# A change to a kernel

A Trainium2 kernel in Tile. Each change is traced through the code before it is run; then its result is given, and at the end why.

## The reference

~~~python
import numpy as np
import jax
import jax.numpy as jnp
def _softmax(x, axis=-1):
    return jax.nn.softmax(x, axis=axis)
def _gelu(x):
    return jax.nn.gelu(x, approximate=True)
def _silu(x):
    return jax.nn.silu(x)
def _sigmoid(x):
    return jax.nn.sigmoid(x)
def _layernorm(x, axis=-1, eps=1e-05):
    m = jnp.mean(x, axis=axis, keepdims=True)
    v = jnp.var(x, axis=axis, keepdims=True)
    return (x - m) / jnp.sqrt(v + eps)
def _scatter_add(tgt, idx, src, axis=0):
    return tgt.at[idx].add(src)
def _segment_sum(src, seg, n):
    return jax.ops.segment_sum(src, seg, n)
kernel_name = 'mk_prb_d1_jaxref_r8_6bbae1'
def setup_inputs(seed: int=0):
    np.random.seed(seed)
    _w = jnp.asarray
    def _L0_attn_setup():
        import jax, jax.numpy as jnp
        import numpy as np
        B, S, E = (4, 128, 128)
        H = 16
        D = E // H
        key = jax.random.key(seed)
        kx, kq, kk, kv, ko = jax.random.split(key, 5)
        scale = 1.0 / np.sqrt(2.0 * E)
        return {'x': jax.random.normal(kx, (B, S, E), dtype=jnp.float32), 'Wq': jax.random.normal(kq, (E, E), dtype=jnp.float32) * scale, 'Wk': jax.random.normal(kk, (E, E), dtype=jnp.float32) * scale, 'Wv': jax.random.normal(kv, (E, E), dtype=jnp.float32) * scale, 'Wo': jax.random.normal(ko, (E, E), dtype=jnp.float32) * scale}
    _L0_attn_in = _L0_attn_setup()
    def _L0_ffn_setup():
        import jax, jax.numpy as jnp
        import numpy as np
        S, B, H = (256, 1, 128)
        N_HEADS = 16
        HEAD_DIM = H // N_HEADS
        E, K, F = (8, 2, 256)
        EPS = 1e-05
        def layernorm(x, w, b):
            mu = jnp.mean(x, axis=-1, keepdims=True)
            var = jnp.mean(jnp.square(x - mu), axis=-1, keepdims=True)
            return (x - mu) * jax.lax.rsqrt(var + EPS) * w + b
        key = jax.random.key(seed)
        ks = jax.random.split(key, 8)
        std = 0.02
        return {'x': jax.random.normal(ks[0], (S, B, H), dtype=jnp.float32), 'ln1_w': jnp.ones((H,), jnp.float32), 'ln1_b': jnp.zeros((H,), jnp.float32), 'in_proj_w': jax.random.normal(ks[1], (3 * H, H), jnp.float32) * std, 'in_proj_b': jnp.zeros((3 * H,), jnp.float32), 'out_proj_w': jax.random.normal(ks[2], (H, H), jnp.float32) * std, 'out_proj_b': jnp.zeros((H,), jnp.float32), 'ln2_w': jnp.ones((H,), jnp.float32), 'ln2_b': jnp.zeros((H,), jnp.float32), 'router_w': jax.random.normal(ks[3], (E, H), jnp.float32) * std, 'w1': jax.random.normal(ks[4], (E, H, F), jnp.float32) * std, 'w2': jax.random.normal(ks[5], (E, F, H), jnp.float32) * std}
    _L0_ffn_in = _L0_ffn_setup()
    _d = {'L0_attn_x': _L0_attn_in['x'], 'L0_attn_Wq': _L0_attn_in['Wq'], 'L0_attn_Wk': _L0_attn_in['Wk'], 'L0_attn_Wv': _L0_attn_in['Wv'], 'L0_attn_Wo': _L0_attn_in['Wo'], 'L0_ffn_ln1_w': _L0_ffn_in['ln1_w'], 'L0_ffn_ln1_b': _L0_ffn_in['ln1_b'], 'L0_ffn_in_proj_w': _L0_ffn_in['in_proj_w'], 'L0_ffn_in_proj_b': _L0_ffn_in['in_proj_b'], 'L0_ffn_out_proj_w': _L0_ffn_in['out_proj_w'], 'L0_ffn_out_proj_b': _L0_ffn_in['out_proj_b'], 'L0_ffn_ln2_w': _L0_ffn_in['ln2_w'], 'L0_ffn_ln2_b': _L0_ffn_in['ln2_b'], 'L0_ffn_router_w': _L0_ffn_in['router_w'], 'L0_ffn_w1': _L0_ffn_in['w1'], 'L0_ffn_w2': _L0_ffn_in['w2']}
    _x0 = _d['L0_attn_x']
    _d['L0_attn_x'] = jax.random.normal(jax.random.fold_in(jax.random.key(seed), 1), (32, 256, 128), dtype=_x0.dtype)
    del _x0
    return _d
def reference(L0_attn_x, L0_attn_Wq, L0_attn_Wk, L0_attn_Wv, L0_attn_Wo, L0_ffn_ln1_w, L0_ffn_ln1_b, L0_ffn_in_proj_w, L0_ffn_in_proj_b, L0_ffn_out_proj_w, L0_ffn_out_proj_b, L0_ffn_ln2_w, L0_ffn_ln2_b, L0_ffn_router_w, L0_ffn_w1, L0_ffn_w2):
    def _L0_attn_ref(x, Wq, Wk, Wv, Wo):
        import jax, jax.numpy as jnp
        import numpy as np
        B, S, E = (4, 128, 128)
        H = 16
        D = E // H
        b, s, e = x.shape
        def split_heads(t):
            return t.reshape(b, s, H, D).transpose(0, 2, 1, 3)
        q = split_heads(x @ Wq)
        k = split_heads(x @ Wk)
        v = split_heads(x @ Wv)
        qc = q - q.mean(axis=-1, keepdims=True)
        kc = k - k.mean(axis=-1, keepdims=True)
        cov = jnp.einsum('bhsd,bhtd->bhst', qc, kc) / D
        q_var = jnp.var(q, axis=-1, ddof=1)
        k_var = jnp.var(k, axis=-1, ddof=1)
        var_comp = q_var[..., :, None] * k_var[..., None, :] / D
        scores = cov + var_comp
        attn = jax.nn.softmax(scores, axis=-1)
        out = jnp.einsum('bhst,bhtd->bhsd', attn, v)
        out = out.transpose(0, 2, 1, 3).reshape(b, s, e)
        return out @ Wo
    def _L0_ffn_ref(x, ln1_w, ln1_b, in_proj_w, in_proj_b, out_proj_w, out_proj_b, ln2_w, ln2_b, router_w, w1, w2):
        import jax, jax.numpy as jnp
        import numpy as np
        S, B, H = (256, 1, 128)
        N_HEADS = 16
        HEAD_DIM = H // N_HEADS
        E, K, F = (8, 2, 256)
        EPS = 1e-05
        def layernorm(x, w, b):
            mu = jnp.mean(x, axis=-1, keepdims=True)
            var = jnp.mean(jnp.square(x - mu), axis=-1, keepdims=True)
            return (x - mu) * jax.lax.rsqrt(var + EPS) * w + b
        s, b, h = x.shape
        hn = layernorm(x, ln1_w, ln1_b)
        qkv = hn @ in_proj_w.T + in_proj_b
        q, k, v = jnp.split(qkv, 3, axis=-1)
        q = q.reshape(s, b, N_HEADS, HEAD_DIM)
        k = k.reshape(s, b, N_HEADS, HEAD_DIM)
        v = v.reshape(s, b, N_HEADS, HEAD_DIM)
        scores = jnp.einsum('sbnd,tbnd->bnst', q, k) / np.sqrt(HEAD_DIM)
        causal = jnp.tril(jnp.ones((s, s), bool))
        scores = jnp.where(causal[None, None], scores, -jnp.inf)
        probs = jax.nn.softmax(scores, axis=-1)
        attn = jnp.einsum('bnst,tbnd->sbnd', probs, v).reshape(s, b, h)
        attn = attn @ out_proj_w.T + out_proj_b
        x1 = x + attn
        hn2 = layernorm(x1, ln2_w, ln2_b).reshape(s * b, h)
        logits = hn2 @ router_w.T
        rp = jax.nn.softmax(logits, axis=-1)
        topw, topi = jax.lax.top_k(rp, K)
        gates = jnp.sum(jax.nn.one_hot(topi, E, dtype=hn2.dtype) * topw[..., None], axis=1)
        hmid = jax.nn.gelu(jnp.einsum('th,ehf->tef', hn2, w1), approximate=False)
        y = jnp.einsum('tef,efh->th', hmid * gates[:, :, None], w2)
        return x1 + y.reshape(s, b, h)
    x = L0_attn_x
    xn = _layernorm(x, axis=-1)
    x = x + _L0_attn_ref(xn, L0_attn_Wq, L0_attn_Wk, L0_attn_Wv, L0_attn_Wo) + _L0_ffn_ref(xn, L0_ffn_ln1_w, L0_ffn_ln1_b, L0_ffn_in_proj_w, L0_ffn_in_proj_b, L0_ffn_out_proj_w, L0_ffn_out_proj_b, L0_ffn_ln2_w, L0_ffn_ln2_b, L0_ffn_router_w, L0_ffn_w1, L0_ffn_w2)
    return x
_drawn_inputs = setup_inputs
def setup_inputs(seed=0):
    import zlib
    import numpy as np
    out = dict(_drawn_inputs(seed))
    spreads = {'L0_ffn_ln1_w': (1.0, 0.6),
     'L0_ffn_ln1_b': (0.0, 0.8),
     'L0_ffn_in_proj_b': (0.0, 0.643),
     'L0_ffn_out_proj_b': (0.0, 0.1),
     'L0_ffn_ln2_w': (1.0, 0.6),
     'L0_ffn_ln2_b': (0.0, 0.8)}
    factors = {'L0_attn_Wq': 8.0,
     'L0_attn_Wk': 8.0,
     'L0_attn_Wv': 3.477,
     'L0_attn_Wo': 3.471,
     'L0_ffn_in_proj_w': 5.426,
     'L0_ffn_out_proj_w': 3.585,
     'L0_ffn_router_w': 8.0,
     'L0_ffn_w1': 8.0,
     'L0_ffn_w2': 8.0}
    for name, (base, spread) in spreads.items():
        noise = np.random.default_rng([zlib.crc32(name.encode()), seed]).standard_normal(out[name].shape)
        drawn = base * np.exp(spread * noise) if base else spread * noise
        out[name] = jnp.asarray(drawn.astype(out[name].dtype))
    for name, factor in factors.items():
        out[name] = (out[name] * factor).astype(out[name].dtype)
    return out
~~~

## The kernel

This version passes the check below. Parts that the changes do not touch are left out, as marked.

~~~python
import math
from contextlib import ExitStack
import numpy as np
import concourse.bass as bass
# ... lines 5 to 11 stand in the diff
PSUM = bass.MemoryType.PSUM
P = 128
NB = 32
SEQ = 256
# ... lines 16 to 21 stand in the diff
C_PAD = C_ID + P
C_VAR = C_PAD + 2 * P
C_ONE9 = C_VAR + P
C_HALF = C_ONE9 + 1
C_M4 = C_HALF + 2
# ... lines 27 to 33 stand in the diff
    for n in range(NH):
        g, m = n // 2 % 2, n // 4 * 2 + n % 2
        for d in range(HD):
            c[8 * n:8 * n + 8, C_PAD + g * P + 16 * m + d] -= 1.0 / HD
            c[8 * n + d, C_PAD + g * P + 16 * m + d] += 1.0
    for m in range(8):
        c[16 * m:16 * m + 8, C_VAR + 16 * m + 8] = 1.0 / (HD - 1)
        c[16 * m + 9, C_ONE9] = 1.0
    p = np.arange(P)
    c[p, C_HALF + (p // 16) % 2] = 1.0
    c[p, C_M4 + (p // 8) % 4] = 1.0
# ... lines 45 to 50 stand in the diff
    ctx: ExitStack,
    tc: tile.TileContext,
    x: bass.AP,
    Wq: bass.AP,
    Wk: bass.AP,
    Wv: bass.AP,
    Wo: bass.AP,
    ln1_w: bass.AP,
    ln1_b: bass.AP,
    in_proj_w: bass.AP,
    in_proj_b: bass.AP,
    out_proj_w: bass.AP,
    out_proj_b: bass.AP,
    ln2_w: bass.AP,
    ln2_b: bass.AP,
    router_w: bass.AP,
    w1: bass.AP,
    w2: bass.AP,
    consts: bass.AP,
    out: bass.AP,
):
# ... lines 72 to 78 stand in the diff
    ident = cst[:, C_ID:C_ID + P]
    cpad = cst[:, C_PAD:C_PAD + 2 * P]
    cvar = cst[:, C_VAR:C_VAR + P]
    one9 = cst[:, C_ONE9:C_ONE9 + 1]
    half = cst[:, C_HALF:C_HALF + 2]
    maskv = cst[:, C_MV:C_MV + P]
# ... lines 85 to 93 stand in the diff
    nc.gpsimd.dma_start(vec[:, 4:7], in_proj_b.rearrange("(t p) -> p t", p=P))
    l1w, l1b, l2w, l2b = (vec[:, n:n + 1] for n in range(4))
    bq, bk, bv = (vec[:, n:n + 1] for n in range(4, 7))
    bout = cp.tile([P, P], F32, name="bout")
    nc.gpsimd.dma_start(bout, out_proj_b.partition_broadcast(P))
    bk4 = cp.tile([P, 4], F32, name="bk4")
    nc.vector.tensor_scalar(bk4, cst[:, C_M4:C_M4 + 4], bk, None, ALU.mult)
    one9s = cp.tile([P, 2], F32, name="one9s")
# ... lines 102 to 109 stand in the diff
    outT = cp.tile([P, P], F32, name="outT")
    rT = cp.tile([P, NE], F32, name="rT")
    wqk = cp.tile([P, 2, 2, P], F32, name="wqk")
    with tc.tile_pool(name="ld", bufs=1) as ld, tc.tile_pool(name="pld", bufs=2, space=PSUM) as pld:
        ipw = ld.tile([P, 3, P], F32, name="ipw")
        nc.scalar.dma_start(ipw, in_proj_w.rearrange("(t p) e -> p t e", p=P))
        opw = ld.tile([P, P], F32, name="opw")
        nc.scalar.dma_start(opw, out_proj_w)
        rw = ld.tile([NE, P], F32, name="rw")
        nc.scalar.dma_start(rw, router_w)
        qkw = ld.tile([P, 2, P], F32, name="qkw")
        nc.scalar.dma_start(qkw[:, 0, :], Wq)
        nc.scalar.dma_start(qkw[:, 1, :], Wk)
        nc.scalar.dma_start(wv, Wv)
        nc.scalar.dma_start(wo, Wo)
        pt = pld.tile([P, 4, P], F32, tag="pt", name="pt0")
        for n in range(3):
            nc.tensor.transpose(pt[:, n, :], ipw[:, n, :], ident)
        nc.tensor.transpose(pt[:, 3, :], opw, ident)
        nc.vector.tensor_copy(inT, pt[:, 0:3, :])
        nc.vector.tensor_copy(outT, pt[:, 3, :])
        pt = pld.tile([P, 4, P], F32, tag="pt", name="pt1")
        nc.tensor.transpose(pt[:, 0, :], qkw[:, 0, :], ident)
        nc.tensor.transpose(pt[:, 1, :], qkw[:, 1, :], ident)
        nc.tensor.transpose(pt[:, 2, 0:NE], rw, ident[0:NE, 0:NE])
        qkT = ld.tile([P, 2, P], F32, name="qkT")
        nc.vector.tensor_copy(qkT, pt[:, 0:2, :])
        nc.vector.tensor_copy(rT, pt[:, 2, 0:NE])
        for n in range(2):
            pw = pld.tile([P, 2 * P], F32, tag="pt", name=f"pw{n}")
            nc.tensor.matmul(pw, qkT[:, n, :], cpad, start=True, stop=True)
            nc.vector.tensor_copy(wqk[:, n].rearrange("p g m -> p (g m)"), pw)
    def norm_stats(pool, src, tag, i):
        st = pool.tile([P, 4, 6], F32, tag="st", name=f"st{tag}{i}")
        mv = pool.tile([P, 4, 2], F32, tag="mv", name=f"mv{tag}{i}")
        for k in range(4):
            nc.vector.bn_stats(st[:, k, :], src[:, k, :])
            nc.vector.bn_aggr(mv[:, k, :], st[:, k, :])
        rs = pool.tile([P, 4, 1], F32, tag="rs", name=f"rs{tag}{i}")
        nc.gpsimd.tensor_scalar(rs, mv[:, :, 1:2], EPS, None, ALU.add)
        nc.gpsimd.tensor_tensor(rs, rs, mhalf, ALU.pow)
        return mv, rs
    def normalise(dst, src, mv, rs):
        for k in range(4):
            nc.vector.tensor_scalar(
                dst[:, k, :], src[:, k, :], mv[:, k, 0:1], rs[:, k, :], ALU.subtract, ALU.mult
            )
    with tc.tile_pool(name="a2", bufs=2) as a2, tc.tile_pool(
        name="pm", bufs=4, space=PSUM
    ) as pm, tc.tile_pool(name="psc", bufs=2, space=PSUM) as psc:
        def transposed(src, tag, i):
            pt = pm.tile([P, 4, P], F32, tag="pm", name=f"pt{tag}{i}")
            for k in range(4):
                nc.tensor.transpose(pt[:, k, :], src[:, k, :], ident)
            return pt.rearrange("p k t -> p (k t)")
        def load(i):
            xt = a2.tile([P, 4, P], F32, tag="xt", name=f"xt{i}", bufs=3)
            for c in range(4):
                nc.sync.dma_start(xt[32 * c:32 * c + 32], xv[i, c])
            return xt
        def front(i, xt):
            mv, rs = norm_stats(a2, xt, "a", i)
            xn = a2.tile([P, 4, P], F32, tag="xn", name=f"xn{i}")
            normalise(xn, xt, mv, rs)
            nc.scalar.copy(xnT[:, i, :], transposed(xn, "a", i))
            mv, rs = norm_stats(a2, xn, "b", i)
            zn = a2.tile([P, 4, P], F32, tag="zn", name=f"zn{i}", bufs=1)
            normalise(zn, xn, mv, rs)
            hT = a2.tile([P, 512], F32, tag="hT", name=f"hT{i}", bufs=1)
            nc.scalar.activation(hT, transposed(zn, "b", i), AF.Identity, bias=l1b, scale=l1w)
            nc.gpsimd.tensor_tensor(xn, xn, bout.unsqueeze(1).to_broadcast([P, 4, P]), ALU.add)
            pq = pm.tile([P, 512], F32, tag="pm", name=f"pq{i}")
            nc.tensor.matmul(pq, inT[:, 0, :], hT, start=True, stop=True)
            qT = a2.tile([P, 512], F32, tag="qT", name=f"qT{i}")
            nc.scalar.activation(qT, pq, AF.Identity, bias=bq, scale=1.0)
            pk = pm.tile([P, 512], F32, tag="pm", name=f"pk{i}")
            nc.tensor.matmul(pk, inT[:, 1, :], hT, start=True, stop=True)
            kb = a2.tile([P, 4, 512], F32, tag="kb", name=f"kb{i}")
            for j in range(4):
                m = cst[:, C_M4 + j:C_M4 + j + 1]
                if j % 2:
                    nc.scalar.activation(kb[:, j, :], pk, AF.Identity, bias=bk4[:, j:j + 1], scale=m)
                else:
                    nc.vector.tensor_scalar(kb[:, j, :], pk, bk, m, ALU.add, ALU.mult)
            vb = a2.tile([P, 4, 4, P], F32, tag="vb", name=f"vb{i}")
            for k in range(4):
                pv = pm.tile([P, 4, P], F32, tag="pm", name=f"pv{i}_{k}")
                hr = a2.tile([P, 4, 4, 32], F32, tag="hr", name=f"hr{i}_{k}")
                nc.scalar.copy(
# ... lines 199 to 201 left out
                    .unsqueeze(2)
                    .to_broadcast([P, 4, 4, 32]),
# ... lines 204 to 212 left out
                nc.vector.tensor_tensor(
                    vb[:, k], pv, maskv.unsqueeze(1).to_broadcast([P, 4, P]), ALU.mult
                )
            return xn, qT, kb, vb
        def attention(i, qT, kb, vb):
            po = pm.tile([P, 4, P], F32, tag="pm", name=f"po{i}")
            for gp in range(2):
                sc = psc.tile([P, 2, 4, P], F32, tag="sc", name=f"sc{i}_{gp}")
                for k in range(4):
                    for gi in range(2):
                        r = 32 * (2 * gp + gi)
                        for c in range(4):
                            o = k * P + 32 * c
                            nc.tensor.matmul(
                                sc[32 * c:32 * c + 32, gi, k, :],
                                qT[r:r + 32, o:o + 32],
                                kb[r:r + 32, :, o:o + 32],
                                start=True,
                                stop=True,
                            )
                s1 = a2.tile([P, 32, 32], F32, tag="s1", name=f"s1{i}_{gp}")
                nc.vector.tensor_tensor(
                    s1,
                    sc.rearrange("p g k (j t) -> p (g k j) t", t=32),
                    causal.unsqueeze(1).to_broadcast([P, 32, 32]),
                    ALU.add,
                )
                mx = a2.tile([P, 32, 1], F32, tag="mx", name=f"mx{i}_{gp}")
                nc.vector.tensor_reduce(mx, s1, AX.X, ALU.max)
                nc.vector.tensor_tensor(s1, s1, mx.to_broadcast([P, 32, 32]), ALU.subtract)
                pr = a2.tile([P, 32, 32], F32, tag="pr", name=f"pr{i}_{gp}")
                nc.scalar.activation(pr, s1, AF.Exp, scale=1.0 / math.sqrt(HD))
                sm = a2.tile([P, 32, 1], F32, tag="sm", name=f"sm{i}_{gp}")
                nc.vector.tensor_reduce(sm, pr, AX.X, ALU.add)
                nc.vector.reciprocal(sm, sm)
                nc.vector.tensor_tensor(pr, pr, sm.to_broadcast([P, 32, 32]), ALU.mult)
                prf = pr.rearrange("p (g k j) t -> p g k (j t)", g=2, k=4)
                for gi in range(2):
                    g = 2 * gp + gi
                    pT = a2.tile([P, 512], F32, tag="pT", name=f"pT{i}_{g}")
                    nc.scalar.copy(pT, transposed(prf[:, gi], f"p{g}_", i))
                    for k in range(4):
                        for c in range(4):
                            o = k * P + 32 * c
                            nc.tensor.matmul(
                                po[32 * g:32 * g + 32, k, 32 * c:32 * c + 32],
                                vb[:, k, c, 32 * g:32 * g + 32],
                                pT[:, o:o + 32],
                                start=True,
                                stop=True,
                            )
# ... lines 264 to 280 stand in the diff
                nc.tensor.matmul(px[:, k, :], oT[:, k, :], outT, start=True, stop=True)
# ... lines 282 to 314 stand in the diff
            xn, qT, kb, vb = made.pop(i)
            oT = attention(i, qT, kb, vb)
            back(i, xts.pop(i), xn, oT)
# ... lines 318 to 325 stand in the diff
    ) as pb:
        NV = 3
        vaugs = []
        for n in range(NV):
            va = b1.tile([P, 2, NH, 32], F32, tag=f"va{n}", name=f"va{n}")
            nc.gpsimd.memset(va, 0.0)
            for h in range(2):
                nc.gpsimd.memset(
                    va.rearrange("p i (m h) d -> p (i m) h d", h=2)[:, :, h, 16 + h:17 + h], 1.0
                )
            vaugs.append(va)
        mts = []
        for n in range(2):
            mt = b1.tile([P, 2, P], F32, tag=f"mt{n}", name=f"mt{n}")
# ... lines 340 to 349 stand in the diff
                nc.tensor.matmul(pv[:, ti, :], xs[s][:, ti * P:(ti + 1) * P], wv, start=True, stop=True)
            vo = vaugs[s % NV].rearrange("p i (m h) d -> p (i m) h d", h=2)
            pi = pv.rearrange("p i (m h d) -> p (i m) h d", h=2, d=HD)
            for h in range(2):
                nc.scalar.copy(vo[:, :, h, 8 * h:8 * h + 8], pi[:, :, h])
        def project(u):
            s, g = divmod(u, 2)
            pps[u] = pp = pb.tile([P, 2, SEQ], F32, tag="pb", name=f"pp{u}")
            for n in range(2):
                nc.tensor.matmul(pp[:, n, :], wqk[:, n, g, :], xs[s], start=(n == 0), stop=(n == 1))
            sqs[u] = sq = b2.tile([P, 2, SEQ], F32, tag="sq", name=f"sq{u}")
            nc.scalar.activation(sq, pp, AF.Square)
        def variances(u):
            pp = pps[u]
            nc.tensor.matmul(pp, cvar, sqs.pop(u), start=False, stop=True, skip_group_check=True)
            qas[u] = qa = b2.tile([P, SEQ], F32, tag="qa", name=f"qa{u}", bufs=4)
            nc.scalar.copy(qa, pp[:, 0, :])
        def keys(u):
            pp = pps.pop(u)[:, 1, :]
            kas[u] = ka = b2.tile([P, 2, SEQ], F32, tag="ka", name=f"ka{u}", bufs=4)
            nc.vector.tensor_scalar(ka[:, 0, :], pp, one9, half[:, 0:1], ALU.add, ALU.mult)
            nc.scalar.activation(ka[:, 1, :], pp, AF.Identity, bias=one9s[:, 1:2], scale=half[:, 1:2])
        def scores(t):
            sm, sT = [], []
            for x in range(2):
                if 0 <= t + LEAD + x < 8 * NU:
                    y = t + LEAD + x
                    sm.append((y, psc.tile([P, 2, SEQ], F32, tag="sm", name=f"sm{y}")))
                if 0 <= t + x < 8 * NU:
                    y = t + x
                    sT.append((y, psc.tile([P, 2, SEQ], F32, tag="sT", name=f"sT{y}")))
            for i in range(2):
                for y, sc in sm:
                    u, h, r = y // 8, y // 4 % 2, 32 * (y % 4)
                    nc.tensor.matmul(
                        sc[:, i, :], qas[u][r:r + 32, i * P:(i + 1) * P], kas[u][r:r + 32, h, :],
                        start=True, stop=True,
                    )
                for y, sc in sT:
                    u, h, r = y // 8, y // 4 % 2, 32 * (y % 4)
                    nc.tensor.matmul(
                        sc[:, i, :], kas[u][r:r + 32, h, i * P:(i + 1) * P], qas[u][r:r + 32, :],
                        start=True, stop=True,
                    )
            for y, sc in sm:
                o = 32 * (y % 4) + 16 * (y // 4 % 2) + 9
                nc.vector.tensor_reduce(mts[y // 8 % 2][:, :, o:o + 1], sc, AX.X, ALU.max, negate=True)
            for y, sc in sT:
                exs[y] = b2.tile([P, 2, SEQ], F32, tag="ex", name=f"ex{y}", bufs=10)
                nc.scalar.activation(exs[y], sc, AF.Exp, scale=1.0 / HD)
        def lessen(u):
            pm_ = pb.tile([P, 2, P], F32, tag="pb", name=f"pm{u}")
            for si in range(2):
                nc.tensor.transpose(pm_[:, si, :], mts[u % 2][:, si, :], ident)
            nc.vector.tensor_tensor(qas[u], qas[u], pm_.rearrange("p i s -> p (i s)"), ALU.add)
        def weigh(u, h):
            s, g = divmod(u, 2)
            if h == 0:
                pos[u] = pav.tile([P, SEQ], F32, tag="pav", name=f"pav{u}")
            for ti in range(2):
                for j in range(4):
                    nc.tensor.matmul(
                        pos[u][32 * j:32 * j + 32, :],
                        vaugs[s % NV][:, ti, 4 * j + 2 * g + h, :],
                        exs[8 * u + 4 * h + j][:, ti, :],
                        start=(h == 0 and ti == 0),
                        stop=(h == 1 and ti == 1),
                    )
            if h == 1:
                oas[u] = b2.tile([P, SEQ], F32, tag="oa", name=f"oa{u}")
                nc.scalar.copy(oas[u], pos.pop(u))
        def divide(u):
            s, g = divmod(u, 2)
            pt = pav.tile([P, 2, P], F32, tag="pav", name=f"pt{u}")
            oa = oas.pop(u)
            for si in range(2):
                nc.tensor.transpose(pt[:, si, :], oa[:, si * P:(si + 1) * P], ident)
            ptv = pt.rearrange("p i (j r) -> p (i j) r", r=32)
            den = b2.tile([P, 8, 2], F32, tag="den", name=f"den{u}")
            nc.vector.reciprocal(den, ptv[:, :, 16:18])
            if g == 0:
                ot[s] = b2.tile([P, 2, P], F32, tag="ot", name=f"ot{s}")
            nc.vector.tensor_tensor(
                ot[s].rearrange("p i (j g h d) -> p (i j) g h d", g=2, h=2, d=HD)[:, :, g],
                ptv[:, :, 0:16].rearrange("p a (h d) -> p a h d", d=HD),
                den.unsqueeze(3).to_broadcast([P, 8, 2, HD]),
                ALU.mult,
            )
        def turn(s):
            pt = pb.tile([P, 2, P], F32, tag="pb", name=f"po{s}")
            o = ot.pop(s)
            for si in range(2):
                nc.tensor.transpose(pt[:, si, :], o[:, si, :], ident)
            oT = b2.tile([P, SEQ], F32, tag="oT", name=f"boT{s}")
# ... lines 444 to 454 stand in the diff
            for u in range(2):
                project(u)
# ... lines 457 to 470 stand in the diff
                    if u % 2 == 1 and 0 <= u // 2 + 1 < NB:
                        values(u // 2 + 1)
                    if 0 <= u - 1 < NU:
                        divide(u - 1)
                    if 0 <= u + 1 < NU:
                        lessen(u + 1)
                if x == 4:
                    if 2 <= u + 3 < NU:
                        project(u + 3)
                    if 0 <= u < NU:
                        weigh(u, 0)
                    if u % 2 == 0 and 0 <= u // 2 + 2 < NB:
                        gather(u // 2 + 2)
# ... lines 484 to 523 stand in the diff
    "L0_ffn_ln2_b", "L0_ffn_router_w", "L0_ffn_w1", "L0_ffn_w2",
]
def kernel(**inputs):
    import concourse.bacc as _bacc
    from concourse.bass_utils import run_bass_kernel_spmd as _run
    nc = _bacc.Bacc("TRN2", target_bir_lowering=False, num_devices=1)
    arrays, args = {}, []
    for name, a in [*((n, inputs[n]) for n in _INS), ("consts", constants())]:
        a = np.ascontiguousarray(a)
        arrays[f"in_{name}_dram"] = a
        args.append(nc.dram_tensor(f"in_{name}_dram", a.shape, mybir.dt.from_np(a.dtype), kind="ExternalInput").ap())
    args.append(nc.dram_tensor("out_0_dram", (NB, SEQ, P), F32, kind="ExternalOutput").ap())
    with tile.TileContext(nc) as tc:
        block_kernel(tc, *args)
    r = _run(nc, [arrays], core_ids=[0])
    return r.results[0]["out_0_dram"]
~~~

## The check

Each version is built for the chip and then run in the instruction-level simulator with its race detector on. The run must end, and the outputs must be finite and agree with the reference within bounds. A version can fail by a data race, a semaphore race, a deadlock, NaN or inf, wrong values, a read of memory that it has not written, or a refusal by the build. The simulator fills memory that was never written with NaN and refuses most reads of bytes that still belong to an earlier tile. Tile gives a tile its slot at its first write; tiles of one tag take their slots in the order in which the code first writes them, while other ready work may be reordered; a deadlock over slots is found when the kernel is built.

## Change 1, to the kernel above

~~~diff
--- before.py
+++ after.py
@@ -5,7 +5,9 @@
 import concourse.tile as tile
 from concourse import mybir
 from concourse._compat import with_exitstack
+from concourse.ap import dram_disjoint_views
 F32 = mybir.dt.float32
+I32 = mybir.dt.int32
 AF = mybir.ActivationFunctionType
 ALU = mybir.AluOpType
 AX = mybir.AxisListType
@@ -16,6 +18,10 @@
 NH, HD = 16, 8
 NE, FF = 8, 256
 NCHUNK = 16
+NTILE = 64
+BLK = 256
+NBLK = 2 * NTILE * P // BLK + NE - 1
+ROW = P + 1
 EPS = 1e-5
 NEG = -1.0e30
 C_ID = 0
@@ -27,7 +33,11 @@
 C_MV = C_M4 + 4
 C_CAUSAL = C_MV + P
 C_IOTA = C_CAUSAL + 32
-C_ALL = C_IOTA + NE
+C_TRI = C_IOTA + NE
+C_ONES = C_TRI + P
+C_BLK = C_ONES + P
+C_BEFORE = C_BLK + NBLK
+C_ALL = C_BEFORE + NE * NE
 def constants():
     c = np.zeros((P, C_ALL), np.float32)
     c[:, C_ID:C_ID + P] = np.eye(P)
@@ -45,6 +55,11 @@
     c[:, C_MV:C_MV + P] = (p[:, None] // 32) == ((p[None, :] // 8) % 4)
     c[:, C_CAUSAL:C_CAUSAL + 32] = np.where(np.arange(32)[None, :] <= (p % 32)[:, None], 0.0, NEG)
     c[:, C_IOTA:C_IOTA + NE] = np.arange(NE) - NE
+    c[:, C_TRI:C_TRI + P] = p[:, None] < p[None, :]
+    c[:, C_ONES:C_ONES + P] = 1.0
+    c[:, C_BLK:C_BLK + NBLK] = BLK * np.arange(NBLK)
+    e = np.arange(NE)
+    c[:, C_BEFORE:C_BEFORE + NE * NE] = (e[None, :] < e[:, None]).reshape(1, -1)
     return c
 @with_exitstack
 def block_kernel(
@@ -72,7 +87,6 @@
     nc = tc.nc
     ctx.enter_context(nc.allow_non_contiguous_dma(reason="vectors over partitions"))
     xv = x.rearrange("s (i c k) e -> i c s k e", c=4, k=4)
-    ov = out.rearrange("s (i c k) e -> i c s k e", c=4, k=4)
     cp = ctx.enter_context(tc.tile_pool(name="cp", bufs=1))
     cst = cp.tile([P, C_ALL], F32, name="cst")
     nc.sync.dma_start(cst, consts)
@@ -85,9 +99,15 @@
     causal = cst[:, C_CAUSAL:C_CAUSAL + 32]
     iota = cst[:, C_IOTA:C_IOTA + NE]
     xnT = cp.tile([P, NCHUNK, 512], F32, name="xnT")
-    hnT2 = cp.tile([P, NCHUNK, 512], F32, name="hnT2")
-    accT = cp.tile([P, NCHUNK, 512], F32, name="accT")
-    gates = cp.tile([P, NCHUNK, 4, NE], F32, name="gates")
+    zx = cp.tile([P, NTILE, ROW], F32, name="zx")
+    lg = cp.tile([P, NTILE, NE], F32, name="lg")
+    dp = ctx.enter_context(tc.tile_pool(name="dp", bufs=1, space=bass.MemoryType.DRAM))
+    resd = dp.tile([NB, SEQ, P], F32, name="resd")
+    xsd = dp.tile([NBLK * BLK, ROW], F32, name="xsd")
+    ysd = dp.tile([NBLK * BLK, P], F32, name="ysd")
+    posd = dp.tile([NB, SEQ, 2], I32, name="posd")
+    xsd_views = dram_disjoint_views(xsd, 2 * NTILE)
+    rv = resd.rearrange("s (i c k) e -> i c s k e", c=4, k=4)
     vec = cp.tile([P, 7], F32, name="vec")
     for n, v in enumerate((ln1_w, ln1_b, ln2_w, ln2_b)):
         nc.gpsimd.dma_start(vec[:, n:n + 1], v.rearrange("(p o) -> p o", o=1))
@@ -102,8 +122,6 @@
     nc.vector.tensor_scalar(one9s, half, one9, None, ALU.mult)
     mhalf = cp.tile([P, 4, 1], F32, name="mhalf")
     nc.vector.memset(mhalf, -0.5)
-    w1s = cp.tile([P, NE, FF], F32, name="w1s")
-    w2s = cp.tile([P, NE, 2, P], F32, name="w2s")
     wv = cp.tile([P, P], F32, name="wv")
     wo = cp.tile([P, P], F32, name="wo")
     inT = cp.tile([P, 3, P], F32, name="inT")
@@ -264,17 +282,6 @@
             oT = a2.tile([P, 4, P], F32, tag="oT", name=f"oT{i}", bufs=1)
             nc.vector.tensor_scalar(oT, po, bv, None, ALU.add)
             return oT
-        def first_max(src, tag, i):
-            m = a2.tile([P, 4, 1], F32, tag="m", name=f"m{tag}{i}")
-            t = a2.tile([P, 4, NE], F32, tag="t", name=f"t{tag}{i}")
-            oh = a2.tile([P, 4, NE], F32, tag=f"oh{tag}", name=f"oh{tag}{i}")
-            io = iota.unsqueeze(1).to_broadcast([P, 4, NE])
-            nc.vector.tensor_reduce(m, src, AX.X, ALU.max)
-            nc.vector.tensor_tensor(t, src, m.to_broadcast([P, 4, NE]), ALU.is_equal)
-            nc.vector.tensor_tensor(t, t, io, ALU.mult)
-            nc.vector.tensor_reduce(m, t, AX.X, ALU.min)
-            nc.vector.tensor_tensor(oh, io, m.to_broadcast([P, 4, NE]), ALU.is_equal)
-            return oh
         def back(i, xt, xn, oT):
             px = pm.tile([P, 4, P], F32, tag="pm", name=f"px{i}")
             for k in range(4):
@@ -282,33 +289,24 @@
             x1 = a2.tile([P, 4, P], F32, tag="x1", name=f"x1{i}")
             nc.vector.tensor_tensor(x1, px, xn, ALU.add)
             nc.gpsimd.tensor_tensor(xt, xt, x1, ALU.add)
+            for c in range(4):
+                nc.sync.dma_start(rv[i, c], xt[32 * c:32 * c + 32])
             mv, rs = norm_stats(a2, x1, "c", i)
-            normalise(x1, x1, mv, rs)
-            nc.scalar.activation(hnT2[:, i, :], transposed(x1, "c", i), AF.Identity, bias=l2b, scale=l2w)
-            nc.scalar.copy(accT[:, i, :], transposed(xt, "d", i))
+            z = zx[:, 4 * i:4 * i + 4, 0:P]
+            normalise(z, x1, mv, rs)
+            h2 = a2.tile([P, 512], F32, tag="h2", name=f"h2{i}")
+            nc.scalar.activation(h2, transposed(z, "c", i), AF.Identity, bias=l2b, scale=l2w)
             pl = pm.tile([P, 4, NE], F32, tag="pm", name=f"pl{i}")
             for k in range(4):
-                nc.tensor.matmul(pl[:, k, :], hnT2[:, i, k * P:(k + 1) * P], rT, start=True, stop=True)
-            m = a2.tile([P, 4, 1], F32, tag="m", name=f"ml{i}")
-            rp = a2.tile([P, 4, NE], F32, tag="rp", name=f"rp{i}")
-            nc.vector.tensor_reduce(m, pl, AX.X, ALU.max)
-            nc.vector.tensor_tensor(rp, pl, m.to_broadcast([P, 4, NE]), ALU.subtract)
-            nc.scalar.activation(rp, rp, AF.Exp)
-            sm = a2.tile([P, 4, 1], F32, tag="sl", name=f"sl{i}")
-            nc.vector.tensor_reduce(sm, rp, AX.X, ALU.add)
-            nc.vector.reciprocal(sm, sm)
-            nc.vector.tensor_tensor(rp, rp, sm.to_broadcast([P, 4, NE]), ALU.mult)
-            oh1 = first_max(rp, "f", i)
-            rest = a2.tile([P, 4, NE], F32, tag="rest", name=f"rest{i}")
-            nc.vector.scalar_tensor_tensor(rest, oh1, -2.0, rp, ALU.mult, ALU.add)
-            oh2 = first_max(rest, "s", i)
-            nc.vector.tensor_tensor(oh1, oh1, oh2, ALU.add)
-            nc.vector.tensor_tensor(gates[:, i], rp, oh1, ALU.mult)
+                nc.tensor.matmul(pl[:, k, :], h2[:, k * P:(k + 1) * P], rT, start=True, stop=True)
+            nc.vector.tensor_copy(lg[:, 4 * i:4 * i + 4, :], pl)
         xts = {0: load(0), 1: load(1)}
         made = {0: front(0, xts[0])}
-        for e in range(NE):
-            nc.gpsimd.dma_start(w1s[:, e, :], w1[e])
-            nc.gpsimd.dma_start(w2s[:, e], w2[e].rearrange("(f p) h -> p f h", p=P))
+        zero = a2.tile([P, NBLK * BLK * ROW // P // 6], F32, tag="zero", name="zero", bufs=1)
+        nc.gpsimd.memset(zero, 0.0)
+        xsz = xsd.rearrange("(p n r) w -> n p (r w)", p=P, n=1)[0].rearrange("p (n w) -> n p w", n=6)
+        for n in range(6):
+            nc.gpsimd.dma_start(xsz[n], zero)
         for i in range(NCHUNK):
             if i + 1 < NCHUNK:
                 made[i + 1] = front(i + 1, xts[i + 1])
@@ -318,8 +316,9 @@
             if i + 2 < NCHUNK:
                 xts[i + 2] = load(i + 2)
     xs_all = xnT.rearrange("p i (k c s) -> p (i k c) s", k=4, c=4)
-    acc_all = accT.rearrange("p i (k c s) -> p (i k c) s", k=4, c=4)
-    with tc.tile_pool(name="b1", bufs=1) as b1, tc.tile_pool(name="b2", bufs=2) as b2, tc.tile_pool(
+    with tc.tile_pool(name="r1", bufs=1) as r1, tc.tile_pool(name="b1", bufs=1) as b1, tc.tile_pool(
+        name="b2", bufs=2
+    ) as b2, tc.tile_pool(name="c2", bufs=2) as c2, tc.tile_pool(
         name="psc", bufs=3, space=PSUM
     ) as psc, tc.tile_pool(name="pav", bufs=1, space=PSUM) as pav, tc.tile_pool(
         name="pb", bufs=1, space=PSUM
@@ -340,10 +339,12 @@
             nc.gpsimd.memset(mt, 0.0)
             mts.append(mt)
         NU = 2 * NB
-        xs, ot, qas, kas, pps, sqs, exs, pos, oas = {}, {}, {}, {}, {}, {}, {}, {}, {}
+        xs, ot, qas, kas, pps, sqs, exs, pos, oas, res = {}, {}, {}, {}, {}, {}, {}, {}, {}, {}
         def gather(s):
             xs[s] = b2.tile([P, SEQ], F32, tag="xs", name=f"xs{s}", bufs=3)
             nc.gpsimd.tensor_copy(xs[s], xs_all[:, :, s])
+            res[s] = b2.tile([P, 2, P], F32, tag="res", name=f"res{s}", bufs=NB // 2 + 4)
+            nc.sync.dma_start(res[s], resd[s].rearrange("(i t) e -> t i e", t=P))
         def values(s):
             pv = pb.tile([P, 2, P], F32, tag="pb", name=f"bv{s}")
             for ti in range(2):
@@ -444,11 +445,184 @@
             nc.vector.tensor_copy(oT, pt.rearrange("p i s -> p (i s)"))
             return oT
         def close(s, oT):
-            py = pb.tile([P, SEQ], F32, tag="pb", name=f"py{s}")
-            nc.tensor.matmul(py, wo, oT, start=True, stop=True)
-            nc.vector.tensor_tensor(acc_all[:, :, s], acc_all[:, :, s], py, ALU.add)
+            py = pb.tile([P, 2, P], F32, tag="pb", name=f"py{s}")
+            for i in range(2):
+                nc.tensor.matmul(py[:, i, :], oT[:, i * P:(i + 1) * P], wo, start=True, stop=True)
+            nc.vector.tensor_tensor(res[s], res[s], py, ALU.add)
+        gt = {}
+        def r_tile(name, *shape, dt=F32):
+            gt[name] = r1.tile([P, *shape], dt, tag=name, name=name)
+            return gt[name]
+        all8 = [P, NTILE, NE]
+        io = iota.unsqueeze(1).to_broadcast(all8)
+        def over8(ap):
+            return ap.to_broadcast(all8)
+        def first_max(src, m, oh):
+            t = gt["t"]
+            yield nc.vector.tensor_reduce(m, src, AX.X, ALU.max)
+            yield nc.vector.tensor_tensor(t, src, over8(m), ALU.is_equal)
+            yield nc.vector.tensor_tensor(t, t, io, ALU.mult)
+            yield nc.vector.tensor_reduce(gt["m"], t, AX.X, ALU.min)
+            yield nc.vector.tensor_tensor(oh, io, over8(gt["m"]), ALU.is_equal)
+        def route():
+            m = r_tile("m", NTILE, 1)
+            t = r_tile("t", NTILE, NE)
+            g1, g2 = r_tile("g1", NTILE, 1), r_tile("g2", NTILE, 1)
+            oh1, oh2 = r_tile("oh1", NTILE, NE), r_tile("oh2", NTILE, NE)
+            yield nc.vector.tensor_reduce(m, lg, AX.X, ALU.max)
+            yield nc.vector.tensor_tensor(lg, lg, over8(m), ALU.subtract)
+            yield nc.scalar.activation(lg, lg, AF.Exp)
+            yield nc.vector.tensor_reduce(m, lg, AX.X, ALU.add)
+            yield nc.vector.reciprocal(m, m)
+            yield nc.vector.tensor_tensor(lg, lg, over8(m), ALU.mult)
+            yield from first_max(lg, g1, oh1)
+            yield nc.vector.scalar_tensor_tensor(lg, oh1, -2.0, lg, ALU.mult, ALU.add)
+            yield from first_max(lg, g2, oh2)
+            a, b = r_tile("cnt0", NTILE, NE), r_tile("cnt1", NTILE, NE)
+            yield nc.vector.tensor_tensor(a, oh1, oh2, ALU.add)
+            d = 1
+            while d < NTILE:
+                yield nc.vector.tensor_tensor(b[:, d:], a[:, d:], a[:, 0:NTILE - d], ALU.add)
+                yield nc.gpsimd.tensor_copy(b[:, 0:d], a[:, 0:d])
+                a, b = b, a
+                d *= 2
+            pc = pb.tile([P, 2, NE], F32, tag="pb", name="pc")
+            nc.tensor.matmul(pc[:, 0, :], cst[:, C_TRI:C_TRI + P], a[:, NTILE - 1, :], start=True, stop=True)
+            nc.tensor.matmul(pc[:, 1, :], cst[:, C_ONES:C_ONES + P], a[:, NTILE - 1, :], start=True, stop=True)
+            n8 = r_tile("n8", 2, NE)
+            yield nc.vector.tensor_copy(n8, pc)
+            cmp1 = r_tile("cmp1", NE, NBLK)
+            blks = cst[:, C_BLK:C_BLK + NBLK]
+            yield nc.vector.tensor_tensor(
+                cmp1,
+                n8[:, 1, :].unsqueeze(2).to_broadcast([P, NE, NBLK]),
+                blks.unsqueeze(1).to_broadcast([P, NE, NBLK]),
+                ALU.is_gt,
+            )
+            nb = r_tile("nb", NE, 1)
+            yield nc.vector.tensor_reduce(nb, cmp1, AX.X, ALU.add)
+            yield nc.vector.tensor_scalar(nb, nb, float(BLK), None, ALU.mult)
+            cmp2 = r_tile("cmp2", NE, NE)
+            before = cst[:, C_BEFORE:C_BEFORE + NE * NE].rearrange("p (a b) -> p a b", b=NE)
+            yield nc.vector.tensor_tensor(
+                cmp2, before, nb.rearrange("p e o -> p o e").to_broadcast([P, NE, NE]), ALU.mult
+            )
+            base = r_tile("base", NE, 1)
+            yield nc.vector.tensor_reduce(base, cmp2, AX.X, ALU.add)
+            yield nc.vector.tensor_tensor(nb, base, nb, ALU.add)
+            yield nc.vector.tensor_tensor(
+                cmp1.rearrange("p e n -> p (e n)").rearrange("p (n e) -> p n e", e=NE),
+                blks.unsqueeze(2).to_broadcast([P, NBLK, NE]),
+                nb.rearrange("p e o -> p o e").to_broadcast([P, NBLK, NE]),
+                ALU.is_ge,
+            )
+            eb = r_tile("eb", NBLK, 1)
+            yield nc.vector.tensor_reduce(
+                eb, cmp1.rearrange("p e n -> p (e n)").rearrange("p (n e) -> p n e", e=NE), AX.X, ALU.add
+            )
+            ebi = r_tile("ebi", NBLK, 1, dt=I32)
+            yield nc.vector.tensor_scalar(ebi, eb, float(NE - 1), None, ALU.min)
+            yield nc.vector.tensor_tensor(
+                n8[:, 0, :], n8[:, 0, :], base.rearrange("p e o -> p (e o)"), ALU.add
+            )
+            yield nc.vector.tensor_scalar(n8[:, 0, :], n8[:, 0, :], -1.0, None, ALU.add)
+            yield nc.vector.tensor_tensor(a, a, n8[:, 0:1, :].to_broadcast(all8), ALU.add)
+            posi = r_tile("posi", NTILE, 2, dt=I32)
+            for n, oh in enumerate((oh1, oh2)):
+                yield nc.vector.tensor_tensor(oh, oh, a, ALU.mult)
+                yield nc.vector.tensor_reduce(m, oh, AX.X, ALU.add)
+                yield nc.vector.tensor_copy(posi[:, :, n:n + 1], m)
+            posv = posd.rearrange("s (i c k) u -> c s i (k u)", c=4, k=4)
+            for c in range(4):
+                nc.sync.dma_start(
+                    posv[c], posi[32 * c:32 * c + 32].rearrange("p (i k) u -> p i (k u)", k=4)
+                )
+            posb = r_tile("posb", NB, 2, 2, dt=I32)
+            for ti in range(2):
+                nc.sync.dma_start(
+                    posb[:, :, ti, :], posd[:, ti * P:(ti + 1) * P, :].rearrange("s t u -> t s u")
+                )
+            for n in range(2):
+                yield nc.gpsimd.tensor_copy(zx[:, :, P:ROW], gt[f"g{n + 1}"])
+                for k in range(NTILE):
+                    yield nc.gpsimd.indirect_dma_start(
+                        xsd_views[n * NTILE + k],
+                        bass.IndirectOffsetOnAxis(ap=posi[:, k, n:n + 1], axis=0),
+                        zx[:, k, :],
+                        None,
+                    )
+        xb, wb, hb, yb = {}, {}, {}, {}
+        def fetch(n):
+            xb[n] = c2.tile([P, 2, ROW], F32, tag="xb", name=f"xb{n}", bufs=5)
+            nc.sync.dma_start(xb[n], xsd[n * BLK:(n + 1) * BLK].rearrange("(p j) w -> p j w", j=2))
+            e = nc.sync.value_load(gt["ebi"][0:1, n, :], min_val=0, max_val=NE - 1)
+            w1b = c2.tile([P, FF], F32, tag="w1b", name=f"w1b{n}", bufs=5)
+            w2b = c2.tile([P, 2, P], F32, tag="w2b", name=f"w2b{n}", bufs=5)
+            nc.sync.dma_start(w1b, w1[bass.ds(e, 1)].rearrange("o p f -> p (o f)"))
+            nc.sync.dma_start(w2b, w2[bass.ds(e, 1)].rearrange("o (f p) h -> p (o f) h", p=P))
+            wb[n] = w1b, w2b
+        def enter(n):
+            px = psc.tile([P, 2, P], F32, tag="sT", name=f"px{n}")
+            for j in range(2):
+                nc.tensor.transpose(px[:, j, :], xb[n][:, j, 0:P], ident)
+            hb[n] = c2.tile([P, BLK], F32, tag="xT", name=f"xT{n}")
+            nc.scalar.activation(
+                hb[n], px.rearrange("p j t -> p (j t)"), AF.Identity, bias=l2b, scale=l2w
+            )
+        def hidden(n):
+            ph = psc.tile([P, 2, BLK], F32, tag="sm", name=f"ph{n}")
+            xT = hb.pop(n)
+            for f in range(2):
+                nc.tensor.matmul(ph[:, f, :], wb[n][0][:, f * P:(f + 1) * P], xT, start=True, stop=True)
+            yb[n] = c2.tile([P, 2, BLK], F32, tag="ge", name=f"ge{n}")
+            nc.scalar.activation(yb[n], ph, AF.Gelu)
+        def leave(n):
+            pe = psc.tile([P, 2, P], F32, tag="sT", name=f"pe{n}")
+            ge, w2b = yb.pop(n), wb.pop(n)[1]
+            for j in range(2):
+                for f in range(2):
+                    nc.tensor.matmul(
+                        pe[:, j, :], ge[:, f, j * P:(j + 1) * P], w2b[:, f, :], start=(f == 0), stop=(f == 1)
+                    )
+            ye = c2.tile([P, 2, P], F32, tag="ye", name=f"ye{n}", bufs=3)
+            x = xb.pop(n)
+            nc.vector.tensor_tensor(ye, pe, x[:, :, P:ROW].to_broadcast([P, 2, P]), ALU.mult)
+            nc.sync.dma_start(ysd[n * BLK:(n + 1) * BLK].rearrange("(p j) h -> p j h", j=2), ye)
+        def experts():
+            for n in range(4):
+                fetch(n)
+            for n in range(-2, NBLK):
+                if n >= 0 and n + 4 < NBLK:
+                    fetch(n + 4)
+                if n + 2 < NBLK:
+                    enter(n + 2)
+                if 0 <= n + 1 < NBLK:
+                    hidden(n + 1)
+                if n >= 0:
+                    leave(n)
+        def combine(ss):
+            for n in range(2):
+                for s in ss:
+                    for ti in range(2):
+                        yield nc.gpsimd.indirect_dma_start(
+                            res[s][:, ti, :],
+                            None,
+                            ysd,
+                            bass.IndirectOffsetOnAxis(ap=gt["posb"][:, s, ti, n:n + 1], axis=0),
+                            compute_op=ALU.add,
+                        )
+            for s in ss:
+                nc.sync.dma_start(out[s].rearrange("(i t) e -> t i e", t=P), res.pop(s))
         LEAD = 14
         oTs = {}
+        todo = []
+        done = 0
+        def some(n):
+            while n > 0 and todo:
+                if next(todo[0], None) is None:
+                    todo.pop(0)
+                else:
+                    n -= 1
         with tc.manual_schedule():
             gather(0)
             gather(1)
@@ -457,14 +631,23 @@
                 variances(u)
                 keys(u)
             values(0)
+            todo.append(route())
             for t in range(-LEAD, 8 * NU + 20, 2):
                 u, x = divmod(t, 8)
+                if u == NU // 2 and x == 0:
+                    some(1000)
+                    experts()
+                some((2, 1, 1, 0)[x // 2] if t < 96 else (3, 3, 2, 0)[x // 2])
                 scores(t)
                 if x == 0:
                     if u % 2 == 1 and 0 <= (u - 3) // 2 < NB:
                         oTs[(u - 3) // 2] = turn((u - 3) // 2)
                     if u % 2 == 0 and 0 <= (u - 4) // 2 < NB:
                         close((u - 4) // 2, oTs.pop((u - 4) // 2))
+                        if u >= NU // 2:
+                            ss = [done, done + 1] if done + 1 <= (u - 4) // 2 else [done]
+                            todo.append(combine(ss))
+                            done += len(ss)
                     if 0 <= u - 1 < NU:
                         weigh(u - 1, 1)
                 if x == 2:
@@ -484,40 +667,11 @@
                 if x == 6 and 2 <= u + 3 < NU:
                     variances(u + 3)
                     keys(u + 3)
-    with tc.tile_pool(name="c2", bufs=3) as c2, tc.tile_pool(name="ph", bufs=3, space=PSUM) as ph, tc.tile_pool(
-        name="pg", bufs=2, space=PSUM
-    ) as pg, tc.tile_pool(name="py", bufs=2, space=PSUM) as pyp, tc.tile_pool(name="pt", bufs=1, space=PSUM) as ptp:
-        for i in range(NCHUNK):
-            pt = ptp.tile([NE, 4, P], F32, tag="pt", name=f"cg{i}")
-            for k in range(4):
-                nc.tensor.transpose(pt[:, k, :], gates[:, i, k, :], ident)
-            gT = c2.tile([NE, 512], F32, tag="gT", name=f"gT{i}")
-            nc.vector.tensor_copy(gT, pt.rearrange("p k t -> p (k t)"))
-            y = pyp.tile([P, 512], F32, tag="y", name=f"y{i}")
-            for e in range(NE):
-                gb = pg.tile([P, 512], F32, tag="gb", name=f"gb{i}_{e}")
-                nc.tensor.matmul(
-                    gb, ident[0:NE, e:e + 1].to_broadcast([NE, P]), gT, start=True, stop=True
-                )
-                for f in range(2):
-                    h = ph.tile([P, 512], F32, tag="h", name=f"h{i}_{e}_{f}")
-                    nc.tensor.matmul(h, w1s[:, e, f * P:(f + 1) * P], hnT2[:, i, :], start=True, stop=True)
-                    ge = c2.tile([P, 512], F32, tag="ge", name=f"ge{i}_{e}_{f}")
-                    nc.scalar.activation(ge, h, AF.Gelu)
-                    gg = c2.tile([P, 512], F32, tag="gg", name=f"gg{i}_{e}_{f}")
-                    nc.vector.tensor_tensor(gg, ge, gb, ALU.mult)
-                    nc.tensor.matmul(
-                        y, w2s[:, e, f, :], gg, start=(e == 0 and f == 0), stop=(e == NE - 1 and f == 1)
-                    )
-            yo = c2.tile([P, 4, P], F32, tag="yo", name=f"yo{i}")
-            nc.vector.tensor_tensor(yo.rearrange("p k t -> p (k t)"), accT[:, i, :], y, ALU.add)
-            pt = ptp.tile([P, 4, P], F32, tag="pt", name=f"co{i}")
-            for k in range(4):
-                nc.tensor.transpose(pt[:, k, :], yo[:, k, :], ident)
-            of = c2.tile([P, 4, P], F32, tag="of", name=f"of{i}")
-            nc.vector.tensor_copy(of, pt)
-            for c in range(4):
-                nc.sync.dma_start(ov[i, c], of[32 * c:32 * c + 32])
+            some(1000)
+            while done < NB:
+                todo.append(combine([done]))
+                some(1000)
+                done += 1
 _INS = [
     "L0_attn_x", "L0_attn_Wq", "L0_attn_Wk", "L0_attn_Wv", "L0_attn_Wo", "L0_ffn_ln1_w", "L0_ffn_ln1_b",
     "L0_ffn_in_proj_w", "L0_ffn_in_proj_b", "L0_ffn_out_proj_w", "L0_ffn_out_proj_b", "L0_ffn_ln2_w",
~~~

### Trace

1. Hunks in order.
- Imports add `dram_disjoint_views` and `I32`.
- Constants: `NBLK = 2*64*128/256 + 7 = 71`, `ROW = 129`; `cst` gains TRI, ONES, BLK and BEFORE.
- `hnT2`, `accT`, `gates`, `w1s`, `w2s` go. SBUF `zx`, `lg` and DRAM `resd`, `xsd`, `ysd`, `posd` arrive.
- `back` writes the residual to `resd`, the normalised row to `zx` and logits to `lg`. `zero` fills `xsd` in six DMAs.
- Stage b adds pools `r1`, `c2` and tag `res` (20 slots). `close` changes operand order.
- `route`, `experts` and `combine` are new, `route` and `combine` fed by `some`. The old expert loop is removed.

2. Space.
- Constants end at 1014 + 64 = 1078 floats, 4312 B.
- `cp`: 4312 + 32768 (`xnT`) + 33024 (`zx`) + 2048 + about 5.7 KB = about 77.9 KB.
- Stage b: va 12288, mt 2048, xs 3072, res 20480, sq 4096, qa 4096, ka 8192, ex 20480, the rest about 6.3 KB: 81.0 KB. `r1` is about 15.3 KB, `c2` about 24.7 KB.
- The total is near 199 000 B against about 212 800. The first stage, with `zero` at 12 212 B, comes to about 177 000 B. Both fit.
- PSUM: psc 3×2, pav 1, pb 1 make 8 banks; the new tiles reuse these tags and none exceeds 2 KiB.

3. Zero fill. 18176 rows × 129 / 128 = 18318 floats per partition, and 18318/6 = 3053 exactly. All of `xsd` is written, so padded rows carry gate 0. They yield gelu(finite) × 0 = 0, with no NaN.

4. Residual. `rv[i, c]` has axes s, k, e, and `xt[32c:32c+32]` is s by (k, e), as in `load`. `res[s]` reads "(i t) e -> t i e". `close` now computes `oT[:, i*P:(i+1)*P].T @ wo`, tokens by channels, matching `res[s][t, i, e]`. The transpose of the former product is right. Each half of `py` is a single start/stop matmul, so clearing the bank's bits loses no pending sum.

5. Routing arithmetic.
- The scan doubles d = 1..32: `b[:, d:]` and `b[:, 0:d]` cover all 64 tiles, then swap. `a` ends as an inclusive count over tiles.
- TRI is p < column, so `pc[:,0]` is the exclusive count over partitions and `pc[:,1]` the total.
- `cmp1` counts n with total > 256n, the ceiling of total/256. `before` at (a, b) is b < a, giving exclusive bases.
- Positions are base + partition prefix + tile prefix − 1: unique, from 0. At most 64 + 7 = 71 blocks are used.
- `eb` counts experts whose end is at or below the block start, capped at 7. All values are exact in fp32.
- `first_max` leaves the softmax maximum in `g1`. After subtracting 2 at that expert, the second goes to `g2`. These are the top two weights.

6. Does a repeated scatter index lose data? The Trainium skill says indices within one indirect scatter must be unique. Step 5 makes them unique across all 128 scatters, because a token's two experts differ. Disjoint treatment of `xsd_views` is therefore truthful. How the helper orders views after the zero fill and before `xsd[n*BLK...]` is not printed; Tile's tracking is expected to do it.

7. Gate column. `zx[:, :, P:ROW]` is copied from g1 before 64 scatters, then overwritten with g2. That write must follow the DMA reads of `zx`. Both go through tile `zx`, so the WAR dependency is tracked. The first scatter reads columns 0..127 written in `back` and column 128 written by this copy.

8. Position maps. `posv[c]` is s, i, (k u), and `posi[32c:]` is split (i k). Tile index 4i+k and partition 32c+s give token 16i+4c+k. `posb[:, s, ti, n]` is token ti*128+t of sequence s, the row order of `res`.

9. Can `pc` deadlock on the single `pb` slot? `pp` lives from `project(u+3)` at x = 4 to `keys` at x = 6. `some` runs before the x = 4 body and gets 0 at x = 6. `pc` is also written and read within one generator step. `turn`, `close`, `values` and `lessen` each finish with their tile within the call. `some((2, 1, 1, 0)[x // 2]` closes this.

10. Experts run at t = 256, reachable from −14 by twos, after `some(1000)`, so `ebi` and every scatter have been issued.
- First trip: blocks 0..3 are fetched. At n = −2 `enter(0)`; n = −1 `enter(1)`, `hidden(0)`; n = 0 `fetch(4)`, the fifth of 5 slots, then `enter(2)`, `hidden(1)`, `leave(0)`. `fetch(5)` follows `leave(0)`.
- Middle: at n = 30, blocks 30..34 are held, five. xT holds 31 and 32; ge holds 30 and 31; each has two slots.
- Last: `leave(70)` writes the last 256 rows, so `ysd` is complete.
- At this point `scores` has already consumed its psc tiles, so sm/sT turn over freely. `pos` sits in pav, untouched.

11. Block layout. `px[:, j, p]` is row 2p+j. `pe[:, j]` takes columns j*P.., so row p is again 2p+j, and `ysd` stores "(p j) h". The gate `x[:, :, P:ROW]` matches. `l2w` and `l2b` are applied per channel after the transpose. w1[e] is H by F, and w2 is split (f p), as contracted. In `pe` the j = 0 group ends before j = 1 starts.

12. Does `res` run out? At u = 36 `gather(20)` needs slot 0. `combine([0,1])` is queued at u = 32 x = 0; 3 + 2 gathers run at x = 2 and 4, 3 more at u = 33 x = 0, and x = 2 ends it with the output DMAs. The release comes first. Afterwards 16 steps per two units serve 8 gathers, while `gather` takes one tile. Last: u = 60..66 queue 28..31 singly; t = 528 is inside the range, `close(31)` happens there, and the final `some(1000)` drains it.

13. Does accumulating into `res[s]` twice lose an addition? The skill warns that an accumulate reads its destination and writes later, and that the same ring gives no order. Both DMAs name the same slice `res[s][:, ti, :]` of one tile, so a tracked write-after-write wait separates them. `close(s)` precedes `combine`, and for every ss its s is at most (u−4)//2. Issue is from GpSimd, as accumulation requires.

14. Names. The loop's `x` shadows the input only after `xv` is made; `leave` has its own. `some` stops on None, but the instruction calls return objects that accept `then_inc`, so generators are not cut short. Removing the old loop drops only consumers of removed tiles; `out` is fully written by 32 sequence stores.

15. Weighing. Arithmetic, layouts, slots and space all close. The riskiest new access is the fetch of `xsd` after scatters through disjoint views over a zero fill. Position uniqueness closes scatter against scatter, but the helper's ordering with whole-tensor accesses is unseen. A race there, or a builder refusal around the dynamic loads, is the remaining possibility. The forecast is a pass.

Verdict before the run: it passes the check (chance of passing: 77 in 100).

### Result

The version gave wrong values.

~~~text
output 0 (32, 256, 128): relative error 4.749e-01 (under 2e-2 is asked for); farthest at (25, 66, 57): 17.27756690979004 for -13.517740249633789
~~~

## Trying a fix

The message reports finite wrong values, relative error 4.749e-01, farthest at sequence 25, token 66, channel 57. `load` gives token 16i+4c+k to partition 32c+s, slice k. `xnT` keeps k before c, and `xs_all` flattens (i k c), so column 66 of `xs[25]` has i=4, k=0, c=2: token 72. The old `acc_all` used that same order, harmless to unmasked attention. The change makes `res[s]` read `resd` in token order, while `close` adds `py` in column order, through `nc.vector.tensor_tensor(res[s], res[s], py, ALU.add)`. Row 66 therefore receives token 72's attention output. Only tokens with c equal to k match. Columns must follow token order; reordering once in `gather` serves the projections and `close`, and keeps `res`, `posb` and `out` as they are.

~~~diff
--- before.py
+++ after.py
@@ -316,5 +316,5 @@
             if i + 2 < NCHUNK:
                 xts[i + 2] = load(i + 2)
-    xs_all = xnT.rearrange("p i (k c s) -> p (i k c) s", k=4, c=4)
+    xs_all = xnT.rearrange("p i (k c s) -> p i c k s", k=4, c=4)
     with tc.tile_pool(name="r1", bufs=1) as r1, tc.tile_pool(name="b1", bufs=1) as b1, tc.tile_pool(
         name="b2", bufs=2
@@ -343,5 +343,7 @@
         def gather(s):
             xs[s] = b2.tile([P, SEQ], F32, tag="xs", name=f"xs{s}", bufs=3)
-            nc.gpsimd.tensor_copy(xs[s], xs_all[:, :, s])
+            nc.gpsimd.tensor_copy(
+                xs[s].rearrange("p (i c k) -> p i c k", c=4, k=4), xs_all[:, :, :, :, s]
+            )
             res[s] = b2.tile([P, 2, P], F32, tag="res", name=f"res{s}", bufs=NB // 2 + 4)
             nc.sync.dma_start(res[s], resd[s].rearrange("(i t) e -> t i e", t=P))
~~~

Both sides of the copy now have shape 128, 16, 4, 4, and column 16i+4c+k holds that very token, so `py`, `res[s]` and the combined expert rows agree. No slot, byte or instruction is added. The new risks are a refusal of the three-dimensional free pattern, though the kernel already uses such patterns, and an expert fault hidden beneath this one. The routing arithmetic and position maps recount cleanly, so a pass is likely. Chance of passing: 88 in 100.

The patched version passed the check.

The pass confirms that the token order was the fault and that the expert path hid no second one within the bounds; the patched version was not run on a chip. The patch cures the fault and gives up nothing of the change, with no ordering added. The two hunks need each other, and no other printed line reads `xs_all`. Permuting the accesses to `res` instead would also reach `posb` and `out`.

## Why change 1 failed

The rule comes from the code: both operands of an add must list tokens in one order. The passing kernel was protected because `acc_all` used the same "(i k c)" order as `xs_all`, so the add matched and the result was stored back in that order. A chip would compute the same wrong sums, since this is plain indexing; not run.

The trace in hindsight. Step 4 went wrong. It called the new product "tokens by channels, matching `res[s][t, i, e]`". It checked the shape and the transpose but assumed that column t of `oT` is token t. Step 12 counted the slots that `gather` takes, but no step derived the token order of `xs_all`, which the diff leaves in "(i k c)" order while it removes the partner line `acc_all = accT.rearrange("p i (k c s) -> p (i k c) s", k=4, c=4)`.

Step 8 had already derived token 16i+4c+k for the position maps. The same count on `xs_all` shows the fault at column 1, which holds token 4.

Step 15's "Arithmetic, layouts, slots and space all close" is false for the layout. Steps 3, 5, 8 and 12 hold on recount: the zero fill, the routing positions, the position maps and the queue that ends with sequence 31. Step 15 kept its doubt for the scatter and fetch of `xsd`, which the patched version leaves as they were and which passed the check.

To carry over. When a change replaces an accumulator that shared a permuted token order with its input, write the token index held by one concrete index of each operand of the new add, chosen where the two orders can differ: here index 1 shows the fault, while index 0 holds token 0 in both orders. An unmasked attention hides a permutation until its output meets naturally ordered rows.
